# A change to a kernel

A Trainium2 kernel in raw Bass. Each change is traced through the code before it is run; then its result is given, and at the end why.

## The inputs

From the reference program:

~~~python
kernel_name = 'mk_recurrent_d2_jaxref_r8_f5b4fe'
~~~

The reference program's inputs, by name, type and shape:

~~~text
L0_attn_hidden_states: float32 [8, 256, 256]
L0_attn_Wq: float32 [3072, 256]
L0_attn_Wk: float32 [3072, 256]
L0_attn_Wv: float32 [2048, 256]
L0_attn_Wo: float32 [256, 2048]
L0_ffn_wq_gate: int32 [704, 256]
L0_ffn_s_gate: float32 [704]
L0_ffn_wq_up: int32 [704, 256]
L0_ffn_s_up: float32 [704]
L0_ffn_wq_down: int32 [256, 704]
L0_ffn_s_down: float32 [256]
L1_attn_w_qkv: float32 [768, 256]
L1_attn_q_norm_w: float32 [16]
L1_attn_k_norm_w: float32 [16]
L1_attn_w_proj: float32 [256, 256]
L1_attn_b_proj: float32 [256]
L1_ffn_router_w: float32 [8, 256]
L1_ffn_gate_w: float32 [8, 256, 176]
L1_ffn_up_w: float32 [8, 256, 176]
L1_ffn_down_w: float32 [8, 176, 256]
L1_ffn_s_gate_w: float32 [256, 352]
L1_ffn_s_gate_b: float32 [352]
L1_ffn_s_up_w: float32 [256, 352]
L1_ffn_s_up_b: float32 [352]
L1_ffn_s_down_w: float32 [352, 256]
L1_ffn_s_down_b: float32 [256]
~~~

## The kernel

This version passes the check below. Parts that the changes do not touch are left out, as marked.

~~~python
from contextlib import ExitStack
import math
import concourse.bass as bass
from concourse import mybir
F32 = mybir.dt.float32
F32R = mybir.dt.float32r
I32 = mybir.dt.int32
ALU = mybir.AluOpType
ACT = mybir.ActivationFunctionType
AX = mybir.AxisListType
P = 128
D = 256
# ... lines 13 to 16 left out
NSTEP = NTOK // STEP
# ... lines 18 to 23 left out
HT = 6
HREST = HID - (HT - 1) * P
H1, D1 = 16, 16
# ... lines 27 to 29 left out
MT = 14
# ... lines 31 to 34 left out
SCALE1 = D1 ** -0.5
# ... lines 36 to 44 left out
NST = NG * NSTEP
# ... lines 46 to 113 left out
def stage_first(nc, a, sh, s0, xn_dram, g_dram, wgu_dram, wd_dram, w1_dram, wp_dram):
    wg_in, wu_in, wd_in, scale_in, scale_rest_in, sd_in = (a[k] for k in ("wg", "wu", "wd", "scale", "scale_rest", "sd"))
    STEPS = (2, 3, 0, 1)
    L = HT * NSTEP
    NHID, NRAW, NSPLIT = 3, 4, 3
# ... lines 119 to 122 left out
    for i in range(len(PIECES)):
        PIECE_AT.setdefault(min(3 + i * 20 // len(PIECES), L - 2), []).append(i)
# ... lines 125 to 127 left out
    with ExitStack() as ctx:
# ... lines 129 to 146 left out
        U = [n.ps(f"up{i}") for i in range(2)]
# ... lines 148 to 169 left out
        with nc.Block() as block:
            @block.sync
            def _(sp):
# ... lines 173 to 217 left out
                for K in range(3, L):
# ... lines 219 to 241 left out
            def _(pool):
# ... lines 243 to 250 left out
                for K in range(L):
# ... lines 252 to 265 left out
            def _(act):
# ... lines 267 to 295 left out
                for K in range(L):
# ... lines 297 to 324 left out
            def _(dve):
# ... lines 326 to 389 left out
                for K in range(L):
                    si, k = divmod(K, HT)
                    dve.wait_ge(S["act_ready"], K + 1)
                    dve.scalar_tensor_tensor(out=act_g[:, K % 2, :], in0=U[K % 2][:, :], scalar=scale[:, k, 1:2],
# ... lines 394 to 418 left out
            def _(pe):
# ... lines 420 to 427 left out
                def up(K):
# ... lines 429 to 436 left out
                    for i, bank in ((0, G[K % 2]), (1, U[K % 2])):
# ... lines 438 to 462 left out
                for K in range(L):
# ... lines 464 to 469 left out
                down(L - 2)
                down(L - 1)
                keep_busy(pe, G[1], ones[:, 0:P], ones[:, :], 18)
def stage_attention0(nc, a, sh, s0, l1, xn_dram, g_dram, w1_dram, wp_dram, wgu_dram):
    UN = 2 * HG
    N = NST * UN
    NJ = 4
# ... lines 477 to 485 left out
        before = [(FIRST[u], own)] if 0 <= own < NST else []
        after = []
# ... lines 488 to 494 left out
    SLOTS = [(st, u) for st in range(-1, NST + 1) for u in range(UN if st < NST else 3)]
    ORDER = [job for slot in SLOTS for part in slot_jobs(*slot) for job in part]
# ... lines 497 to 521 left out
    with ExitStack() as ctx:
# ... lines 523 to 558 left out
        with nc.Block() as block:
# ... lines 560 to 643 left out
            def _(pool):
# ... lines 645 to 674 left out
                for st, u in SLOTS:
# ... lines 676 to 693 left out
            def _(act):
# ... lines 695 to 719 left out
                for st, u in SLOTS:
# ... lines 721 to 742 left out
            def _(dve):
# ... lines 744 to 802 left out
                for st, u in SLOTS:
# ... lines 804 to 840 left out
            def _(pe):
# ... lines 842 to 903 left out
                        if n >= 2:
                            pe.wait_ge(S["out_free"], n // 2)
                        pe.wait_ge(S["job_free"], JOB["v3", d] + 1)
                    for kc in range(2):
                        vv = [v[:, d % 2, s, 2 * bb + kc, h * DV:(h + 1) * DV] for s in range(2)]
                        pp = [pt[:, n % 2, s, kc * SEQ:(kc + 1) * SEQ] for s in range(2)]
                        i = product(pe, PO[:, bb * SEQ:(bb + 1) * SEQ], vv, pp, kc == 0, kc == 1)
                    i.then_inc(S["pv_done"], 1)
                def rest(bank, count):
                    keep_busy(pe, bank, sh.wh[:, W_O:W_O + P], sh.wh[:, W_O:W_O + 512], count)
                for st, u in SLOTS:
                    n = UN * st + u
                    first, second = slot_jobs(st, u)
                    if n == -1:
                        rest(PO, 8)
                    if 0 <= n + 1 < N:
                        scores(n + 1)
                    for job in first:
                        do_job(job)
                    if n == N - 1:
                        pe.wait_ge(S["exp_ready"], N - 1)
                        rest(PS[(N - 2) % 2], 7)
                    if 0 <= n < N:
                        turn(n)
                    if n == -2:
                        rest(PO, 8)
                    if n == N + 1:
                        rest(PS[(N - 2) % 2], 5)
                    for job in second:
                        do_job(job)
                    if 0 <= n - 1 < N:
                        values(n - 1)
                rest(PS[(N - 2) % 2], 9)
def stage_layer1(nc, sh, l1, wgu_dram, wd_dram, ct_dram, qs_dram, ks_dram, out):
    N = BATCH * H1
    L = MT * NSTEP
    NJ, NPS, NSTK, NGU, ND, NCB, NHID = 3, 1, 4, 3, 3, 3, 3
    PER_LOAD = 2
    SLOTS = range(-H1, N + 5)
    T, Q, V, S_, P_, LOG, CMB, GU, DH = 4, 12, 12, 4, 12, 20, 4, 12, 6
    COST = {"T": T, "Q0": Q, "Q1": Q, "V": V, "P0": P_, "P1": P_, "L": LOG, "C": CMB, "g": GU // 2, "G": GU // 2, "u": GU // 2, "U": GU // 2, "D0": DH, "D1": DH}
    UNIT, SLOT_GOAL, EARLY_GOAL = 10, 28.7, 18
    def X_AT(m):
        return (8, 9) if m == 0 else (8, 10)
    def attn_jobs(n):
        b, u = divmod(n, H1)
        jobs = []
        if b + 1 < BATCH and u in (0, 1, 5):
            jobs.append((("Q0", "Q1", None, None, None, "V")[u], b + 1))
        if u == 3 and b + 2 < BATCH:
            jobs.append(("T", b + 2))
        if u in (3, 4) and b >= 1:
            jobs.append((f"P{u - 3}", b - 1))
        if b + 1 < BATCH and u in X_AT(b + 1):
            jobs.append((f"X{X_AT(b + 1).index(u)}", b + 1))
        s, r = divmod(n + 12, 2 * H1)
        if r in (0, 7 if s == 0 else 5) and 0 <= s < NSTEP:
            jobs.append(("L" if r == 0 else "C", s))
        return jobs
    def cost(job):
        return COST[job[0]] if job[0] in COST else S_
    PIECES = [x for K in range(L + 2) for x in (("g", K), ("G", K), ("D0", K - 2), ("u", K), ("U", K), ("D1", K - 2))
              if x[1] >= 0 and not (K >= L and x[1] == K)]
    ITEMS, left, credit = {}, list(PIECES), 0.0
    for n in SLOTS:
        ITEMS[n] = attn_jobs(n)
        if n >= -12:
            credit += (SLOT_GOAL - UNIT if n >= 0 else EARLY_GOAL) - sum(cost(j) for j in ITEMS[n])
            if left and left[0][0] in "GU":
                credit -= cost(left[0])
                ITEMS[n] = [left.pop(0)] + ITEMS[n]
            while left and (credit >= cost(left[0]) / 2 or n == SLOTS[-1]):
                credit -= cost(left[0])
                ITEMS[n] = ITEMS[n] + [left.pop(0)]
    for s in range(NSTEP):
        items = ITEMS[2 * H1 * s - 12]
        first = items.index(("L", s))
        behind = [i for i, x in enumerate(items) if i > first and x[0][0] not in "Dgu"]
        last = behind[2] if len(behind) > 2 else len(items)
        items[first:last] = [("l", s)] + items[first + 1:last] + [("L", s)]
# ... lines 984 to 991 stand in the diff
    MERGE_AT = {max(n + 2, 2 * H1 * (s + 1) + 6) + 2 * i: (s, i) for n, s in SUM_AT.items() for i in range(4)}
    def halves(n):
        k = (len(ITEMS[n]) + 1) // 2
        return ITEMS[n][:k], ITEMS[n][k:]
    def step_of(K):
        return divmod(K, MT)
    def is_shared(K):
        return K % MT < NSH
    def routed_before(K):
        s, k = step_of(K)
        return s * ME + max(k - NSH, 0)
    def shared_before(K):
        s, k = step_of(K)
        return s * NSH + min(k, NSH)
    def experts(t):
        first, last = t * P // I1, (t * P + P - 1) // I1
        return [(e, max(e * I1 - t * P, 0), min((e + 1) * I1 - t * P, P)) for e in range(first, last + 1)]
    CB_COUNT, at = [], [0] * NCB
    for j in range(ME * NSTEP):
        at[j % NCB] += 16 * len(experts(j % ME))
        CB_COUNT.append(at[j % NCB])
    with ExitStack() as ctx:
        n_ = Names(nc, ctx, "l1_")
        x1, ident, w, wp, pt, wgu, xt = sh.x1, sh.ident, l1.w, l1.wp, l1.pt, l1.wgu, l1.xt
        s1 = n_.sb("s1", [P, 2, TT, D])
        xs = n_.sb("xs", [P, 2, 2, KC, STEP], F32R)
        qk, sqr = n_.sb("qk", [P, TB, 2 * D]), n_.sb("sqr", [P, TB, 2 * D])
        ss, rq, tq, three_halves = (n_.sb(s, [P, 4 * H1]) for s in ("ss", "rq", "tq", "three_halves"))
        tqk = n_.sb("tqk", [P, 2, 2, 2, SEQ], F32R)
        zq, sk = n_.sb("zq", [P, 2, NSTK, SEQ], F32R), n_.sb("sk", [P, NSTK, SEQ], F32R, shift=OFF)
        vc = n_.sb("vc", [P, 2, TB, H1, D1], F32R)
        vp = n_.sb("vp", [P, TB, VG, VBLK], F32R, shift=OFF)
        pr = n_.sb("pr", [P, 3, 2, SEQ])
        ot = n_.sb("ot", [P, 2, VG, SEQ], F32R, shift=OFF)
        nb, sm, ri = (n_.sb(s, [P, 3, 2]) for s in ("nb", "sm", "ri"))
        gt, ga = n_.sb("gt", [P, 2, STEP]), n_.sb("ga", [P, 2, STEP])
        gz = n_.sb("gz", [P, STEP])
        hid = n_.sb("hid", [P, NHID, 2, STEP], F32R, shift=OFF)
        wd = n_.sb("wd", [P, ND, 2, D], F32R)
        cb = n_.sb("cb", [P, NCB, STEP])
        lg, eq, oh, oh2 = (n_.sb(s, [P, TT, E]) for s in ("lg", "eq", "oh", "oh2"))
        m1 = n_.sb("m1", [P, TT])
        ct = n_.sb("ct", [E, STEP])
        y, yt = n_.sb("y", [P, 2, 2 * D]), n_.sb("yt", [P, 2, 2 * D])
        PJ = [n_.ps(f"job{i}") for i in range(NJ)]
        PS = [n_.ps(f"score{i}") for i in range(NPS)]
        PT = n_.ps("turn")
        PO = n_.ps("out")
        Y = [n_.ps(f"down{i}") for i in range(2)]
        job_free = [n_.sem(f"job_free{i}") for i in range(NJ)]
        gu_in = l1.gu_in
        zq_in, sk_in = ([n_.sem(f"{s}_in{i}") for i in range(NSTK // PER_LOAD)] for s in ("zq", "sk"))
        tqk_out = [n_.sem(f"tqk_out{i}") for i in range(2)]
        d_in, cb_in = ([n_.sem(f"{s}_in{i}") for i in range(3)] for s in ("d", "cb"))
        ct_stored = [n_.sem(f"ct_stored{i}") for i in range(2)]
        S = {s: n_.sem(s) for s in (
            "own", "consts", "zeroed", "vp_zeroed", "job_full", "xs_hi", "v_hi", "spread",
            "sq_ready", "ms_ready", "newton", "scaled", "weighted", "turned_hi",
            "score_full", "max_ready", "exp_ready", "sum_inv", "norm_ready", "turn_full", "turn_hi", "turn_free",
            "pv_done", "out_hi", "out_free", "tanh_ready", "gate_done", "cmul", "hid_hi", "hid_lo", "down_done",
            "lg_exp", "cm_ready", "y_ready", "y_tanh", "y_act", "gated", "merged", "last_merged", "stored")}
        def wait_free(engine, item):
            i = JOB[item]
            engine.wait_ge(job_free[i % NJ], i // NJ + 1)
        def wait_full(engine, item):
            engine.wait_ge(S["job_full"], JOB[item] + 1)
        def stack_of(i):
            return i % (NSTK // PER_LOAD)
        def bank_of(item):
            return PJ[JOB[item] % NJ] if item in JOB else None
        def free_of(item):
            return job_free[JOB[item] % NJ]
        def tokens(m, t):
            at = (m % 2) * SEQ + t * P
            return slice(at, at + P)
        def wait_merged(engine, s):
            engine.wait_ge(S["merged"], 2 * s + 2)
        with nc.Block() as block:
            @block.sync
            def _(sp):
                def load_gu(K):
                    if K >= NGU:
                        sp.wait_ge(S["job_full"], JOB["U", K - NGU] + 1)
                    sp.dma_start(wgu[:, K % NGU].bitcast(F32), wgu_dram[K % MT]).then_inc(gu_in[K % NGU], 16)
                def load_d(K):
                    if K >= ND:
                        sp.wait_ge(S["down_done"], 2 * (K - ND) + 2)
                    sp.dma_start(wd[:, K % ND].bitcast(F32), wd_dram[K % MT]).then_inc(d_in[K % ND], 16)
                def store_combine(s):
                    wait_free(sp, ("C", s))
                    if s >= 2:
                        sp.wait_ge(S["cmul"], ME * (s - 1))
                    sp.dma_start(ct_dram[s % 2], ct[:, :]).then_inc(ct_stored[s % 2], 16)
                    sp.wait_ge(ct_stored[s % 2], 16 * (s // 2 + 1))
                def load_cb(K):
                    s, k = step_of(K)
                    j = routed_before(K)
                    if j >= NCB:
                        sp.wait_ge(S["cmul"], j - NCB + 1)
                    for e, lo, hi in experts(k - NSH):
                        sp.dma_start(cb[lo:hi, j % NCB, :], ct_dram[s % 2, e:e + 1, :].broadcast_to([hi - lo, STEP]))\
                          .then_inc(cb_in[j % NCB], 16)
                def store_stack(m, half):
                    wait_free(sp, (f"X{half}", m))
                    for low in range(2):
                        sp.dma_start(qs_dram[m % 2, half, :, :, low].rearrange("h d p n -> (h d) p n"), tqk[:, half, 0, low, :].bitcast(F32))                           .then_inc(tqk_out[half], 16)
                        sp.dma_start(ks_dram[m % 2, half, :, low].rearrange("h d p n -> h (d p) n"), tqk[:, half, 1, low, :].bitcast(F32))                           .then_inc(tqk_out[half], 16)
                def load_stack(i):
                    pair = i * PER_LOAD
                    m, p = divmod(pair, H1 // 2)
                    at = slice(pair % NSTK, pair % NSTK + PER_LOAD)
                    if p % 4 == 0:
                        sp.wait_ge(tqk_out[p // 4], 16 * 4 * (m + 1))
                    if pair >= NSTK:
                        sp.wait_ge(S["score_full"], 2 * (pair + PER_LOAD - NSTK))
                    half, j = divmod(p, 4)
                    for h in range(2):
                        own = qs_dram[m % 2, half, h, :, :, j:j + PER_LOAD].rearrange("d c p n -> (d c) (p n)")
                        sp.dma_start(zq[64 * h:64 * h + 64, h, at, :].bitcast(F32).rearrange("r p n -> r (p n)"),
                                      own.unsqueeze(0).broadcast_to([2, 2 * D1, PER_LOAD * SEQ])).then_inc(zq_in[stack_of(i)], 16)
                    own = ks_dram[m % 2, half, :, :, :, j:j + PER_LOAD].rearrange("h c d p n -> (h c d) (p n)")
                    sp.dma_start(sk[:, at, :].bitcast(F32).rearrange("r p n -> r (p n)"),
                                  own.unsqueeze(1).broadcast_to([4 * D1, 2, PER_LOAD * SEQ])).then_inc(sk_in[stack_of(i)], 16)
                def transfers(n):
                    m, u = n // H1 + 1, n % H1
                    if m < BATCH and u - 1 in X_AT(m):
                        store_stack(m, X_AT(m).index(u - 1))
                    if n % (2 * PER_LOAD) == 0 and 0 <= n // (2 * PER_LOAD) + 1 < N // (2 * PER_LOAD):
                        load_stack(n // (2 * PER_LOAD) + 1)
                def store(s):
                    for i in range(2):
                        if (s, i) == (NSTEP - 1, 1):
                            sp.wait_ge(S["last_merged"], 1)
                        else:
# ... lines 1126 to 1145 stand in the diff
            def _(pool):
                def pow_x(m):
                    pool.wait_ge(l1.ve_ready, m + 1)
                    pool.tensor_tensor(l1.rs[:, :], l1.ve[:, :], l1.mhalf[:, :], ALU.pow).then_inc(l1.rs_ready, 1)
                def root_rms(m, i):
                    if i == 0:
                        pool.wait_ge(S["ms_ready"], m + 1)
                    k = m * 12 + 4 * i
                    pool.tensor_tensor(tq[:, :], rq[:, :], rq[:, :], ALU.mult).then_inc(S["newton"], 1)
                    pool.wait_ge(S["newton"], k + 1)
                    pool.tensor_tensor(tq[:, :], tq[:, :], ss[:, :], ALU.mult).then_inc(S["newton"], 1)
                    pool.wait_ge(S["newton"], k + 2)
                    pool.tensor_tensor(tq[:, :], three_halves[:, :], tq[:, :], ALU.subtract).then_inc(S["newton"], 1)
                    pool.wait_ge(S["newton"], k + 3)
                    pool.tensor_tensor(rq[:, :], rq[:, :], tq[:, :], ALU.mult).then_inc(S["newton"], 1)
                    if i < 2:
                        pool.wait_ge(S["newton"], k + 4)
                def weigh(m):
                    pool.wait_ge(S["scaled"], m + 1)
                    pool.tensor_tensor(qk[:, :, 0:D], qk[:, :, 0:D], sh.nqk[:, :].unsqueeze(1).broadcast_to([P, TB, D]), ALU.mult)\
                        .then_inc(S["weighted"], 1)
                def spread(m, a):
                    if a == 0:
                        wait_free(pool, ("V", m))
                        pool.wait_ge(S["v_hi"], m + 1)
                    if m == 0 and a == 0:
                        pool.wait_ge(S["vp_zeroed"], 1)
                    if m >= 1:
                        pool.wait_ge(S["pv_done"], H1 * (m - 1) + 4 * a + 4)
                    for part in range(2):
                        to = vp[:, :, a, :].rearrange("p t (e w) -> p t e w", w=VSTRIDE)[:, :, :, part * D1:(part + 1) * D1]
                        i = pool.tensor_copy(to, vc[:, part, :, 4 * a:4 * a + 4, :])
                    i.then_inc(S["spread"], 1)
                def normalise(n):
                    pool.wait_ge(S["sum_inv"], n + 1)
                    e = pr[:, n % 3]
                    pool.tensor_tensor(e, e, ri[:, n % 3, :].unsqueeze(2).broadcast_to([P, 2, SEQ]), ALU.mult)\
                        .then_inc(S["norm_ready"], 1)
                def combine(K):
                    j = routed_before(K)
                    wait_free(pool, ("U", K))
                    pool.wait_ge(cb_in[j % NCB], CB_COUNT[j])
                    pool.tensor_tensor(ga[:, K % 2, :], ga[:, K % 2, :], cb[:, j % NCB, :], ALU.mult).then_inc(S["cmul"], 1)
                def hid_lo(K):
                    pool.wait_ge(S["hid_hi"], K + 1)
                    pool.tensor_tensor(hid[:, K % NHID, 1, :], ga[:, K % 2, :], hid[:, K % NHID, 0, :], ALU.subtract).then_inc(S["hid_lo"], 1)
                def gate_out(s, i):
                    yy = y[:, i, :].rearrange("p (t d) -> p t d", t=2)
                    pool.wait_ge(S["y_act"], 2 * s + i + 1)
                    wait_free(pool, ("P1", 2 * s + i))
                    pool.tensor_tensor(yy, yy, s1[:, s % 2, 2 * i:2 * i + 2, :], ALU.mult).then_inc(S["gated"], 1)
                def merge(s, i):
                    at = slice(s * TT + 2 * i, s * TT + 2 * i + 2)
                    yy = y[:, i, :].rearrange("p (t d) -> p t d", t=2)
                    pool.wait_ge(S["gated"], 2 * s + i + 1)
                    pool.tensor_tensor(x1[:, at, :], x1[:, at, :], yy, ALU.add).then_inc(S["merged"], 1)
                pool.memset(three_halves[:, :], 1.5).then_inc(S["consts"], 1)
                pool.wait_ge(S["consts"], 1)
                pool.wait_ge(l1.xn_ready, 2)
                pool.memset(vp[:, :, :, :].bitcast(F32), 0.0).then_inc(S["vp_zeroed"], 1)
                for n in SLOTS:
                    b, u = divmod(n, H1)
                    if b + 1 < BATCH:
                        if u in (3, 4, 5):
                            root_rms(b + 1, u - 3)
                        if u == 7:
                            weigh(b + 1)
                        if u in (6, 11, 15):
                            spread(b + 1, (u - 6 + 1) // 5)
                    if u == 2 and 0 <= b < BATCH:
                        spread(b, 3)
                    if u == 15 and 0 <= b + 1 and b + 3 < BATCH:
                        pow_x(b + 3)
                    if n in MERGE_AT and MERGE_AT[n][0] < NSTEP - 1:
                        s, i = MERGE_AT[n]
                        (merge if i % 2 else gate_out)(s, i // 2)
                    if 0 <= n + 1 < N:
                        normalise(n + 1)
                    for K in HID_AT[n]:
                        hid_lo(K)
# ... lines 1226 to 1231 left out
            def _(act):
                def job_out(item):
# ... lines 1234 to 1255 left out
                    elif name == "C":
# ... lines 1257 to 1294 left out
                def hid_hi(K):
                    if is_shared(K):
                        wait_free(act, ("U", K))
# ... lines 1298 to 1307 left out
                for n in SLOTS:
# ... lines 1309 to 1313 left out
                    if r == 1 and 0 <= s < NSTEP:
                        wait_free(act, ("L", s))
# ... lines 1316 to 1329 left out
            def _(dve):
# ... lines 1331 to 1343 left out
                def job_out(item):
# ... lines 1345 to 1374 left out
                    elif name == "L":
# ... lines 1376 to 1394 left out
                    elif name == "U":
# ... lines 1396 to 1403 left out
                def sum_squares(m):
                    dve.wait_ge(S["sq_ready"], (m + 1) * TB)
                    own(dve.tensor_reduce(ss[:, :].rearrange("p (g q) -> p g q", q=4), sqr[:, :, :].rearrange("p t (g d q) -> p (t g) q d", d=D1, q=4), AX.X, ALU.add))
                    own(dve.tensor_scalar(ss[:, :], ss[:, :], 0.5 / D1, RMS_EPS / 2, ALU.mult, ALU.add))
                    dve.tensor_scalar(rq[:, :].bitcast(I32), ss[:, :].bitcast(I32), -0.5, ROOT_BITS, ALU.mult, ALU.add)\
                       .then_inc(S["ms_ready"], 1)
                def scale_rows(m):
# ... lines 1411 to 1413 left out
                    dve.tensor_tensor(qk[:, :, :].rearrange("p t (g d q) -> p (t g) d q", d=D1, q=4),
                                      qk[:, :, :].rearrange("p t (g d q) -> p (t g) d q", d=D1, q=4),
                                      rq[:, :].rearrange("p (g q) -> p g q", q=4).unsqueeze(2).broadcast_to([P, 16, D1, 4]), ALU.mult).then_inc(S["scaled"], 1)
# ... lines 1417 to 1419 left out
                def routing(s, part):
# ... lines 1421 to 1436 left out
                    else:
# ... lines 1438 to 1440 left out
                        if s >= 1:
                            wait_full(dve, ("C", s - 1))
# ... lines 1443 to 1460 left out
                for n in SLOTS:
# ... lines 1462 to 1502 left out
                if SLOTS[-1] in SUM_AT:
                    y_act(SUM_AT[SLOTS[-1]])
# ... lines 1505 to 1511 left out
            def _(pe):
                def do_item(item):
                    name, m = item
                    if name[0] == "D":
# ... lines 1516 to 1518 left out
                        pe.wait_ge(d_in[m % ND], 16 * (m // ND + 1))
                        if k == 0 and s >= 1:
                            pe.wait_ge(S["y_ready"], 2 * (s - 1) + half + 1)
                        wh, wl = (wd[:, m % ND, q, :] for q in range(2))
# ... lines 1523 to 1574 left out
                    elif name == "C":
# ... lines 1576 to 1578 left out
                    else:
# ... lines 1580 to 1584 left out
                        if name == "g":
                            pe.wait_ge(gu_in[m % NGU], 16 * (m // NGU + 1))
                        a = g * 2 * P + c * P
                        i = product(pe, bank[:, :], [wgu[:, m % NGU, q, a:a + P] for q in range(2)],
# ... lines 1589 to 1633 left out
                for n in SLOTS:
# ... lines 1635 to 1647 left out
def program(nc, a, out):
# ... lines 1649 to 1655 left out
    qs = nc.dram_tensor("qs_scratch", [2, 2, 2, D1, 2, 4, SEQ], F32, kind="Internal").ap()
    ks = nc.dram_tensor("ks_scratch", [2, 2, 2, 2, D1, 4, SEQ], F32, kind="Internal").ap()
# ... lines 1658 to 1673 left out
def head_columns(w):
    import numpy as np
    qk = w[0:2 * D].reshape(2, 2, 4, 2, D1, D).transpose(0, 1, 3, 4, 2, 5).reshape(2 * D, D)
    return np.concatenate([qk, w[2 * D:]])
def proj_rows(w):
    import numpy as np
    rows = [[(VG * a + p // (2 * D1)) * D1 + p % D1 for p in range(P)] for a in range(VG)]
# ... lines 1681 to 1745 left out
~~~

## The check

Each version is built for the chip and then run in the instruction-level simulator with its race detector on. The run must end, and the outputs must be finite and agree with the reference within bounds. A version can fail by a data race, a semaphore race, a deadlock, NaN or inf, wrong values, a read of memory that it has not written, or a refusal by the build. The simulator fills memory that was never written with NaN and refuses most reads of bytes that still belong to an earlier tile.

## Change 1, to the kernel above

~~~diff
--- before.py
+++ after.py
@@ -984,8 +984,6 @@
     AT = {item: n for n in SLOTS for item in ITEMS[n]}
     ORDER = [("T", 0)] + [item for n in SLOTS for item in ITEMS[n] if item[0][0] not in "Dgul"]
     JOB = {item: i for i, item in enumerate(ORDER)}
-    OPENS = [AT["D1", K - 1 - ND] if K > ND else AT["U", K] - 2 for K in range(L + 1)]
-    STACK_AT = [[n for n in SLOTS if (OPENS[K - 1] if K else SLOTS[0] - 1) < n <= (OPENS[K] if K < L else SLOTS[-1])] for K in range(L + 1)]
     U_AT = {n: [K for K in range(L) if AT["U", K] == n] for n in SLOTS}
     HID_AT = {n: [K for K in range(L) if AT["U", K] + 1 == n] for n in SLOTS}
     SUM_AT = {AT["D1", MT * (s + 1) - 1] + 1: s for s in range(NSTEP)}
@@ -1126,20 +1124,27 @@
                             sp.wait_ge(S["merged"], 2 * s + i + 1)
                         sp.dma_start(out[s, i * 2 * P:(i + 1) * 2 * P].rearrange("(t p) d -> p t d", p=P),
                                      x1[:, s * TT + 2 * i:s * TT + 2 * i + 2, :]).then_inc(S["stored"], 16)
+                due = [SLOTS[0]]
+                def stack_until(n):
+                    while due[0] <= n:
+                        transfers(due[0])
+                        due[0] += 1
                 for K in range(L + 1):
-                    for n in STACK_AT[K]:
-                        transfers(n)
                     if 2 <= K < L:
+                        stack_until(AT["U", K - NGU] if K >= NGU else SLOTS[0])
                         load_gu(K)
                     if K >= 1:
+                        stack_until(AT["D1", K - 1 - ND] if K > ND else SLOTS[0])
                         load_d(K - 1)
                     s, k = step_of(K)
                     if k == NSH + 1 and s < NSTEP:
+                        stack_until(AT["C", s])
                         store_combine(s)
                     if K >= 1 and not is_shared(K - 1):
                         load_cb(K - 1)
                     if K >= 26 and (K - 26) % MT == 0:
                         store((K - 26) // MT)
+                stack_until(SLOTS[-1])
                 store(NSTEP - 1)
                 sp.wait_ge(S["stored"], 32 * NSTEP)
             @block.gpsimd
~~~

### Trace

1. The hunks.
 - Hunk 1 deletes the build-time lists `OPENS` and `STACK_AT`, which fixed the iteration K of the sync queue in which each `transfers(n)` was issued.
 - Hunk 2 adds a cursor `due = [SLOTS[0]]` and `stack_until(n)`, which issues `transfers` in slot order up to n.
 - The loop now calls it before `load_gu(K)`, `load_d(K - 1)` and `store_combine(s)`, and after the loop with `SLOTS[-1]`.
 - Touched by issue order only are, among others: DRAM `qs_dram`/`ks_dram`, SBUF `tqk`, `zq`, `sk`, `wgu`, `wd`, and the semaphores `tqk_out`, `zq_in`, `sk_in`, `gu_in`, `d_in`. No shape or semaphore target moves.

2. Names and keys of the new calls. `AT` covers every item of `ITEMS`. `("U", K - NGU)` is asked for K from 3, so index 0 up. `("D1", K - 1 - ND)` is asked for K > 3, so index 0 up to L-4. `("C", s)` comes from `attn_jobs` at n + 12 = 32s + 7 for s = 0 (n = -5) and 32s + 5 otherwise (n = 25 for s = 1). All exist. The printed lines use `STACK_AT` only in the removed loop.

3. Is every slot issued exactly once? `due[0]` starts at -16 and rises by one per call. A smaller argument does nothing. `stack_until(SLOTS[-1])` runs to N+4. The set and order of transfers therefore equal the old ones; the tail does nothing for n ≥ N, because `m < BATCH` and the `load_stack` bound both fail.

4. What a transfer waits on. `store_stack(m, half)` at slot n waits for `job_free` of the X job placed at slot n-1: for m = 0, slots -7 and -6 against jobs at -8 and -7. `load_stack(n//4 + 1)` at slot n serves units n+4 to n+7. Its wait is `score_full >= 2 * (pair + PER_LOAD - NSTK)`, with pair = n/2+2, so n: units up to n-1 scored. At n = 24 that is pair 14 and value 24. Its `tqk_out` wait, 64·(m+1), is met by four DMAs of each earlier m on that half, all issued earlier on this queue. So each wait concerns work at slot n or before.

5. Can a weight wait strand a transfer that its own event needs? `load_gu(K)` waits for `job_full` of U(K-3). Every transfer up to the slot of that job has just been issued, covering stack data for at least four units beyond. `load_d(K-1)` waits for `down_done >= 2 * (K-1-ND) + 2`, the end of D1(K-4), with transfers up to its slot issued first. In both cases the blocking event needs no later stack.

6. The reverse question: can a transfer wait for work that needs a weight queued behind it? `PIECES` places D1(K-4) in round K-2, after U(K-2). Before `load_gu(K)` the cursor reaches at most round K-3, apart from a C slot. That work needs `wgu` up to K-3 and `wd` up to K-5, both issued. Before `load_d(K-1)` it reaches round K-2: `wgu` K-2 and `wd` K-4, both issued. At K = 4 that is the slot of D1(0), needing gu up to 2 and d 0. The last call at K = L has the same distances. This direction has no cycle.

7. `store_combine(s)`. For s = 0 the cursor goes to -5, so both `store_stack(0, ·)` calls go out, waiting for X jobs at -8 and -7. For s = 1 the argument is 25, which the cursor has already passed by then, so `store_stack(2, 0)` (X job at slot 24) and the load at 24 are already out. Does slot 25 need gu beyond K = 14+NSH+1? The queue then waits for C at that very slot anyway, by `wait_free(sp, ("C", s))`, so the transfers up to that slot ask for nothing later than the existing wait. From the costs, a round is 36 and credit per slot about 18.7 less jobs, which puts slot 25 near round 15, within the loads issued.

8. `load_cb(K-1)` waits `cmul >= j - NCB + 1`, the multiply of routed index j-3, which is K-4 or an earlier round. The call site of `combine` is left out. Its data is U(K-4), earlier than D1(K-4), up to which the transfers are out.

9. `store(0)` at K = 26 waits `merged >= 2`. `MERGE_AT` puts that at max(AT[D1,13]+3, 38) + 6, so slot 44 or later. The cursor has reached AT["D1", 22], in round 24, estimated from the costs near slot 50. The old `OPENS[26]` was the same D1(22). Later steps repeat the spacing: K = 40 gives round 38, near 85, against a merge near 76. It closes with room.

10. Do the early loads now race? `load_gu(2)` and `load_d(0)` to `load_d(2)` no longer follow transfers up to AT["U", K]-2. `wd` is allocated in this stage, and its first three slots are first written here; no printed reader touches them before `d_in`. `load_gu(2)` writes slot 2 of `l1.wgu` for the first trip, with no guard in the loader before or after. The removed transfers guarded X and score data, not `wgu` or `wd`. The stage boundary is not printed, but is not altered.

11. Reuse of slots. For `wgu`, U(K-3) full orders the PE reads before the overwrite and the `gu_in` wait before the next increment. For `wd`, `down_done` does the same. The Trainium skill's DMA page says DMAs on one queue are unordered without the completion semaphore. No added pair relies on queue order: DRAM scratch reads still wait on the full `tqk_out`, and `ct_dram` reads follow `sp.wait_ge(ct_stored[s % 2], ...)`.

12. Does the scratch overwrite for m against m-2 still hold? The relative order of transfers is unchanged. `store_stack(m)` waits for X(m), which follows on PE the scores of batch m-2 that consumed the loads through `zq_in`/`sk_in`. The ordering survives.

13. Weighing. The riskiest point is an in-order sync queue blocking on a slot whose stack load is still behind it. `stack_until(AT["U", K - NGU] ...)` and its siblings close it, since each issues all transfers up to the awaited slot first. No race or missing wait was found. The forecast is that it passes.

Verdict before the run: it passes the check (chance of passing: 90 in 100).

### Result

The version passed the check. It also gave the right result on a Trainium2 chip.

## Why change 1 passed

A near version deadlocked:

~~~text
DeadlockException: Deadlock detected!
simulate(): machine quiescent with 11 timeline(s) still parked — deadlock:
  Core 0: PE waits for SP, SP waits for PE.
  Core 0: PE is stuck at I-18103 (EventSemaphore, just before kernel.py:1604): l1_zq_in0 (Sem197) is 96 and must be >= 128. SP I-12598 (DMACopy, kernel.py:1110) would add 16, but comes 2 instructions after I-12595, where SP is stuck; 25 more instructions would add to it.
  Core 0: SP is stuck at I-12595 (DMACopy, kernel.py:1079): l1_down_done (Sem241) is 23 and must be >= 24. PE I-18116 (Matmult, kernel.py:1528) would add 1, but comes 12 instructions after I-18103, where PE is stuck; 88 more instructions would add to it.
[cut]
~~~

From that version to this one:

~~~diff
--- before.py
+++ after.py
@@ -985,6 +985,4 @@
     ORDER = [("T", 0)] + [item for n in SLOTS for item in ITEMS[n] if item[0][0] not in "Dgul"]
     JOB = {item: i for i, item in enumerate(ORDER)}
-    OPENS = [AT["U", K - NGU] if K >= NGU else SLOTS[0] for K in range(L + 1)]
-    STACK_AT = [[n for n in SLOTS if (OPENS[K - 1] if K else SLOTS[0] - 1) < n <= (OPENS[K] if K < L else SLOTS[-1])] for K in range(L + 1)]
     U_AT = {n: [K for K in range(L) if AT["U", K] == n] for n in SLOTS}
     HID_AT = {n: [K for K in range(L) if AT["U", K] + 1 == n] for n in SLOTS}
@@ -1127,13 +1125,19 @@
                         sp.dma_start(out[s, i * 2 * P:(i + 1) * 2 * P].rearrange("(t p) d -> p t d", p=P),
                                      x1[:, s * TT + 2 * i:s * TT + 2 * i + 2, :]).then_inc(S["stored"], 16)
+                due = [SLOTS[0]]
+                def stack_until(n):
+                    while due[0] <= n:
+                        transfers(due[0])
+                        due[0] += 1
                 for K in range(L + 1):
-                    for n in STACK_AT[K]:
-                        transfers(n)
                     if 2 <= K < L:
+                        stack_until(AT["U", K - NGU] if K >= NGU else SLOTS[0])
                         load_gu(K)
                     if K >= 1:
+                        stack_until(AT["D1", K - 1 - ND] if K > ND else SLOTS[0])
                         load_d(K - 1)
                     s, k = step_of(K)
                     if k == NSH + 1 and s < NSTEP:
+                        stack_until(AT["C", s])
                         store_combine(s)
                     if K >= 1 and not is_shared(K - 1):
@@ -1141,4 +1145,5 @@
                     if K >= 26 and (K - 26) % MT == 0:
                         store((K - 26) // MT)
+                stack_until(SLOTS[-1])
                 store(NSTEP - 1)
                 sp.wait_ge(S["stored"], 32 * NSTEP)
~~~

The easiest place to break is the in-order sync queue: `load_d(K - 1)` blocks on `down_done` until the down product D1(K-4) has run. The tensor queue may need a stack load before it reaches that product.

The near version released transfers only to `AT["U", K - NGU]`, ahead of both loads. `PIECES` puts D1(K-4) after U(K-2), so its slot can lie beyond that of U(K-3).

Its message shows this. `l1_down_done` at 23 and needing 24 fits `2 * (K - ND) + 2` for the `wd` load of index 14, which awaits D1(11); so K = 15 and the cursor stood at U(12). `l1_zq_in0` at 96 and needing 128 fits the fourth load on that semaphore (32 each): `load_stack(6)`, issued by `transfers(20)` and serving units 24 to 27. That load was queued behind the blocked `wd` load, while the tensor engine waited for it 12 instructions before the matmul.

Now `stack_until(AT["D1", K - 1 - ND] if K > ND else SLOTS[0])` issues every transfer up to the awaited product's slot first. The other two calls in the loop do the same for `job_full` and for the C job. The original kernel had this protection through `OPENS` built on `AT["D1", K - 1 - ND]`. The rule comes from the code and the message.

The trace in hindsight. The forecast was right. Step 5 decided it, with step 6 for the opposite direction; step 5 names the pair that the near version left uncovered.

Step 4 is false in "met by four DMAs of each earlier m on that half": earlier batches give only 64·m. The wait of 64·(m+1) also needs the four of batch m itself, which are on the queue already.

Steps 7 and 9 rest on slot estimates from costs, and step 7 also on an unprinted `NSH`. Step 8 rests on the left-out call of `combine`, step 10 on the unprinted stage boundary. The passing run settles these for the simulator, and the correct chip result shows no harm in that run.

To carry over. When loads on one in-order queue are regrouped, check for each blocking wait that every load the awaited work needs is queued ahead of it, using that wait's own event (here D1, not U) as the bound.
